# A change to a kernel

A Trainium2 kernel in raw Bass. Each change is traced through the code before it is run; then its result is given, and at the end why.

## The inputs

From the reference program:

~~~python
kernel_name = 'mk_xattn_seq_d1_seqx_r4_df9f0c'
_drawn_inputs = setup_inputs
def setup_inputs(seed: int=0):
    np.random.seed(seed)
    _w = jnp.asarray
    def _rec_inputs():
        import jax
        import jax.numpy as jnp
        _rk = jax.random.key(seed)
        x = -0.000296 + 1 * jax.random.normal(jax.random.fold_in(_rk, 1), (16, 256, 320), jnp.float32)
        _lenS = 256 - jax.random.randint(jax.random.fold_in(_rk, 7), (16,), 0, max(1, 256 // 4) + 1, jnp.int32)
        _lenS2 = 120 - jax.random.randint(jax.random.fold_in(_rk, 8), (16,), 0, max(1, 120 // 4) + 1, jnp.int32)
        _ctx_2048P = jax.random.normal(jax.random.fold_in(_rk, 11), (16, 16, 512), jnp.float32)
        _ctx_2048c = jax.random.dirichlet(jax.random.fold_in(_rk, 511), 0.3 * jnp.ones((16,), jnp.float32), (16, 120))
        _ctx_2048t = jnp.einsum('bsk,bkd->bsd', _ctx_2048c, _ctx_2048P)
        _ctx_2048t = _ctx_2048t * jax.lax.rsqrt(jnp.mean(jnp.square(_ctx_2048t)) + 1e-12) * 0.953939
        ctx_2048 = 0.00100794 + 0.99956 * (_ctx_2048t + 0.3 * jax.random.normal(jax.random.fold_in(_rk, 611), (16, 120, 512), jnp.float32))
        fside_S_0 = jax.random.uniform(jax.random.fold_in(_rk, 12), (256,), jnp.float32, 0.0, 0.999707)
        return (x, ctx_2048, fside_S_0)
    x, ctx_2048, fside_S_0 = _rec_inputs()
    def _L0_xattn_setup():
        import jax, jax.numpy as jnp
        import numpy as np
        import math
        HEADS = 20
        NUM_TOKENS = 4
        SEM_SCALE = 0.5
        IP_SCALE = 1.0
        TEXT_LEN = 77
        def _split_heads(x, B, H, D):
            return x.reshape(B, -1, H, D).transpose(0, 2, 1, 3)
        key = jax.random.key(seed)
        ks = jax.random.split(key, 10)
        B, S, C, CD = (4, 1024, 320, 512)
        def g(k, shape, std=1.0):
            return jax.random.normal(k, shape, dtype=jnp.float32) * std
        return {'hidden_states': g(ks[0], (B, S, C)), 'encoder_hidden_states': g(ks[1], (B, TEXT_LEN + NUM_TOKENS, CD)), 'spatial_mask': jax.random.uniform(ks[2], (S,), dtype=jnp.float32), 'Wq': g(ks[3], (C, C), 1.0 / math.sqrt(C)), 'Wk': g(ks[4], (CD, C), 1.0 / math.sqrt(CD)), 'Wv': g(ks[5], (CD, C), 1.0 / math.sqrt(CD)), 'Wk_ip': g(ks[6], (CD, C), 1.0 / math.sqrt(CD)), 'Wv_ip': g(ks[7], (CD, C), 1.0 / math.sqrt(CD)), 'Wout': g(ks[8], (C, C), 1.0 / math.sqrt(C)), 'bout': jnp.zeros((C,), dtype=jnp.float32)}
    _L0_xattn_all = _L0_xattn_setup()
    _L0_xattn_in = {k: v for k, v in _L0_xattn_all.items() if k in ('Wq', 'Wk', 'Wv', 'Wk_ip', 'Wv_ip', 'Wout', 'bout')}
    del _L0_xattn_all
    return {'x': x, 'ctx_2048': ctx_2048, 'fside_S_0': fside_S_0, 'L0_xattn_Wq': _L0_xattn_in['Wq'], 'L0_xattn_Wk': _L0_xattn_in['Wk'], 'L0_xattn_Wv': _L0_xattn_in['Wv'], 'L0_xattn_Wk_ip': _L0_xattn_in['Wk_ip'], 'L0_xattn_Wv_ip': _L0_xattn_in['Wv_ip'], 'L0_xattn_Wout': _L0_xattn_in['Wout'], 'L0_xattn_bout': _L0_xattn_in['bout']}
def setup_inputs(seed=0):
    import zlib
    import numpy as np
    out = dict(_drawn_inputs(seed))
    spreads = {'L0_xattn_bout': (0.0, 0.1)}
    factors = {}
    for name, (base, spread) in spreads.items():
        noise = np.random.default_rng([zlib.crc32(name.encode()), seed]).standard_normal(out[name].shape)
        drawn = base * np.exp(spread * noise) if base else spread * noise
        out[name] = jnp.asarray(drawn.astype(out[name].dtype))
    for name, factor in factors.items():
        out[name] = (out[name] * factor).astype(out[name].dtype)
    return out
~~~

## The kernel

This version passes the check below.

~~~python
from contextlib import ExitStack
import concourse.bass as bass
from concourse import mybir
F32 = mybir.dt.float32
BF16 = mybir.dt.bfloat16
U16 = mybir.dt.uint16
ALU = mybir.AluOpType
ACT = mybir.ActivationFunctionType
AX_X = mybir.AxisListType.X
B, S, C, CD = 16, 256, 320, 512
H = 20
D = C // H
T, N = 77, 43
TOK = T + N
P = 128
PAIRS = B // 2
Q2 = 2 * S
TOK2 = 2 * TOK
KC = CD // P
CH = [(0, 8), (1, 8), (2, 4)]
ROWS = [D * nh for _, nh in CH]
TILES = Q2 // P
HG = 4
G = H // HG
GB = 4
GROUPS = B // GB
SCALE = 1.0 / D ** 0.5
SEM_SCALE = 0.5
Q_PART = [0, 0, 0, 1, 1, 2]
K_PART = [0, 1, 2, 0, 1, 0]
SLOTS = len(Q_PART)
R_QK = SLOTS * D
R_SEM = R_QK
R_MAX = R_QK + 1
R_ALL = R_MAX + 6
VG = [(G + 1) // 2, G // 2]
IP0 = 2 * T
CHUNKS = VG[0]
STEPS = [(g, u) for c in range(CHUNKS) for u in range(2) for g in (2 * c, 2 * c + 1) if g < G]
N_PV = len(STEPS)
LAST_SUM = 2 * TILES
PAIR_AT = [0, 1, 2, 3, 4, 5, 6, 7]
LAST_AT = [3, 4, 5, 6]
QUERIES_AT = [0, 2, 4]
VALUES_AT = [1, 7, 9]
PROJECT_AT = [0, 1, 2, 3]
G_AT, L_AT, PT_AT, SEM_AT, LN_AT = 6, 6, 8, 9, 8
BIAS_AT = [5, 5, 6, 9]
START = "K K K Q0 K Q1 K Q2 G K K L K P K S K K K".split()
LH = P
N_ST = 2 * N_PV
NUMS_AT = [n for n, (g, u) in enumerate(STEPS) if g % 2 or g == G - 1]
C_ID = 0
C_COEF = C_ID + P
C_END = C_COEF + 4
B_ID = 0
B_SELT = B_ID + P
B_SELQ = B_SELT + TOK
B_END = B_SELQ + HG * N
def xattn_kernel(nc, xT, xr, ctxT, fside, wq, wk, wkip, wv, wout, bout, cf, cb, krows, out):
    ctx = ExitStack()
    with ctx:
        def sb(name, shape, dt):
            return ctx.enter_context(nc.sbuf_tensor(name, shape, dt))
        def sem(name):
            return ctx.enter_context(nc.semaphore(name))
        cfs = sb("cfs", [P, C_END], F32)
        cbs = sb("cbs", [P, B_END], BF16)
        wq_sb = sb("wq_sb", [P, 3, C], F32)
        wv_sb = sb("wv_sb", [P, KC, 2, C], F32)
        wout_sb = sb("wout_sb", [P, CHUNKS, C], F32)
        bias_sb = sb("bias_sb", [P, C], F32)
        mask_raw = sb("mask_raw", [P, S], F32)
        mask_sb = sb("mask_sb", [P, S], F32)
        ident = cfs[:, C_ID:C_ID + P]
        coef = cfs[:, C_COEF:C_END]
        ident_b = cbs[:, B_ID:B_ID + P]
        sel_t = cbs[:, B_SELT:B_SELT + TOK]
        sel_q = cbs[:, B_SELQ:B_END]
        weights_exps = sb("weights_exps", [P, 2 * KC * C], F32)
        wk_sb = weights_exps[:, 0:KC * C].rearrange("p (k n) -> p k n", k=KC)
        wkip_sb = weights_exps[:, KC * C:2 * KC * C].rearrange("p (k n) -> p k n", k=KC)
        row_exps = [weights_exps[:, 2 * HG * TOK * i:2 * HG * TOK * (i + 1)].rearrange("p (h t) -> p h t", t=TOK)
                    for i in range(2)]
        acc_exps = weights_exps[:, 4 * HG * TOK:5 * HG * TOK].rearrange("p (h t) -> p h t", t=TOK)
        ctx_hs_ob = sb("ctx_hs_ob", [P, 4 * KC * TOK2], F32)
        ctx_g = [ctx_hs_ob[:, 2 * KC * TOK2 * i:2 * KC * TOK2 * (i + 1)].rearrange("p (g k t) -> p g k t", g=2, k=KC)
                 for i in range(2)]
        hs = ctx_hs_ob[:, 0:CHUNKS * Q2].rearrange("p (g q) -> p g q", g=CHUNKS)
        ob = ctx_hs_ob[:, CHUNKS * Q2:CHUNKS * Q2 + TILES * C].rearrange("p (t n) -> p t n", t=TILES)
        v_ip = ctx_hs_ob[0:2 * N, CHUNKS * Q2 + TILES * C:CHUNKS * Q2 + TILES * C + 2 * CHUNKS * HG * 32].rearrange(
            "p (e h d) -> p e h d", e=2, d=32)
        rest = [sb(f"rest{i}", [P, Q2], F32) for i in range(2)]
        k_parts = sb("k_parts", [P, 3, 3, B * TOK], BF16)
        xT_sb = sb("xT_sb", [P, 3, Q2], F32)
        ctx_sb = [sb(f"ctx_sb{i}", [P, KC, TOK2], F32) for i in range(2)]
        xr_sb = sb("xr_sb", [P, TILES, C], F32)
        k_rest = [xr_sb[:, 2 * i:2 * i + 2, :].rearrange("p t n -> p (t n)") for i in range(2)]
        q_parts = sb("q_parts", [P, 3, 3, Q2], BF16)
        qpack = [sb(f"qpack{i}", [R_ALL, H, Q2], BF16) for i in range(2)]
        kpack = [sb(f"kpack{i}", [R_ALL, H, TOK2], BF16) for i in range(2)]
        v_sb = [[sb(f"v_sb{i}{u}", [TOK, 2, CHUNKS * HG, 32], F32) for u in range(2)] for i in range(2)]
        sempack = [sb(f"sempack{i}", [P, Q2], BF16) for i in range(2)]
        g_sb = [sb(f"g_sb{u}", [T, 3, N], F32) for u in range(2)]
        sem_low = sb("sem_low", [P, Q2], BF16)
        sem_hi = sb("sem_hi", [P, Q2], BF16)
        sem_mid = sem_hi
        sem_rest = sb("sem_rest", [P, Q2], F32)
        l_max = sb("l_max", [P, TILES], F32)
        l_den = sb("l_den", [P, TILES], F32)
        l_rec = sb("l_rec", [P, TILES], F32)
        l_exp = sb("l_exp", [P, TILES, T], F32)
        pT_sb = sb("pT_sb", [T, Q2], F32)
        m_neg = sb("m_neg", [P, 2, TILES * H], F32)
        z_sum = sb("z_sum", [P, 2, TILES * H], F32)
        z_ln = sb("z_ln", [P, 2, TILES * H], F32)
        m_rest = z_ln
        m_parts = sb("m_parts", [P, TILES, 3, 2, H], BF16)
        mT_sb = sb("mT_sb", [6 * H, Q2], BF16)
        pt = [sb(f"pt{i}", [TOK, HG, S], F32) for i in range(2)]
        def bank(name, banks=1):
            return ctx.enter_context(nc.psum_tensor(name, [P, 512 * banks], F32))
        PJ = [bank(f"PJ{i}") for i in range(2)]
        SQ2 = bank("SQ2", 2)
        SQ = [SQ2[:, 512 * i:512 * (i + 1)] for i in range(2)]
        LG = bank("LG")
        ST = [bank(f"ST{i}") for i in range(2)]
        NU = bank("NU")
        d_const, d_wk, d_wkip, d_wq, d_w, d_ctx_g = sem("d_const"), sem("d_wk"), sem("d_wkip"), sem("d_wq"), sem("d_w"), [sem("d_ctx_g0"), sem("d_ctx_g1")]
        d_xT, d_ctx, d_xr = sem("d_xT"), sem("d_ctx"), sem("d_xr")
        d_kpack = [sem(f"d_kpack{c}") for c in range(3)]
        d_qpack = [sem(f"d_qpack{c}") for c in range(3)]
        d_mrow, d_semrow, d_out = sem("d_mrow"), sem("d_semrow"), sem("d_out")
        k_mm, k_hi, k_rs, k_mid, k_low = (sem(n) for n in ("k_mm", "k_hi", "k_rs", "k_mid", "k_low"))
        q_mm, q_hi, q_rs, q_mid, q_low = (sem(n) for n in ("q_mm", "q_hi", "q_rs", "q_mid", "q_low"))
        v_mm, v_done, g_done = sem("v_mm"), sem("v_done"), sem("g_done")
        l_mm, l_maxed, l_exped, l_normed = sem("l_mm"), sem("l_maxed"), sem("l_exped"), sem("l_normed")
        l_recip = sem("l_recip")
        pT_mm, pT_done, sem_mm = sem("pT_mm"), sem("pT_done"), sem("sem_mm")
        s_hi, s_rest, s_mid, s_pack, s_low = (sem(n) for n in ("s_hi", "s_rest", "s_mid", "s_pack", "s_low"))
        sq_mm, sq_max, sq_sub, sq_exp = sem("sq_mm"), sem("sq_max"), sem("sq_sub"), sem("sq_exp")
        last_mm, last_max, g_mm = sem("last_mm"), sem("last_max"), sem("g_mm")
        sq_sum, sq_acc, ln_done = sem("sq_sum"), sem("sq_acc"), sem("ln_done")
        m_step, m_split, mT_mm, mT_done = sem("m_step"), sem("m_split"), sem("mT_mm"), sem("mT_done")
        st_mm, exped, masked, pv_mm, hs_done = sem("st_mm"), sem("exped"), sem("masked"), sem("pv_mm"), sem("hs_done")
        o_mm, o_done, xb_done = sem("o_mm"), sem("o_done"), sem("xb_done")
        mask_set, v_zero, d_v, parts_zero = (sem(n) for n in ("mask_set", "v_zero", "d_v", "parts_zero"))
        D_PACK = 16 * SLOTS
        ST_OF = [min(2 * 2 * 2 * (c + 1), N_ST) for c in range(3)]
        block = ctx.enter_context(nc.Block())
        def need(eng, s, value):
            if isinstance(value, int) and value <= 0:
                return
            eng.wait_ge(s, value)
        def output_bank(j, t):
            return [LG, SQ[0], SQ[1], PJ[0]][t] if isinstance(j, int) and j == PAIRS + 1 else LG
        def mask_on_vector(j):
            return isinstance(j, int) and j == PAIRS
        def mask_probs(eng, j, n):
            need(eng, exped, N_ST * (j - 1) + 2 * n + 2)
            eng.tensor_tensor(pt[n % 2][:, :, :], pt[n % 2][:, :, :],
                              mask_sb[0:TOK, :].unsqueeze(1).broadcast_to((TOK, HG, S)), ALU.mult).then_inc(masked, 1)
        def run(eng, iteration):
            iteration(0, 0, False, False, True, True)
            iteration(1, 1, False, True, True, True)
            with eng.Fori(0, PAIRS // 2 - 2) as i:
                iteration(2 * i + 2, 0, True, True, True, True)
                iteration(2 * i + 3, 1, True, True, True, True)
            iteration(PAIRS - 2, 0, True, True, True, True)
            iteration(PAIRS - 1, 1, True, True, True, False)
            iteration(PAIRS, 0, True, True, False, False)
            iteration(PAIRS + 1, 1, True, False, False, False)
        @block.sync
        def _(sp):
            sp.dma_start(ctx_g[0], ctxT[0:2].rearrange("g p k t -> p g k t")).then_inc(d_ctx_g[0], 16)
            for k in range(KC):
                sp.dma_start(wk_sb[:, k, :], wk[k]).then_inc(d_wk, 16)
            for k in range(KC):
                sp.dma_start(wkip_sb[:, k, :], wkip[k]).then_inc(d_wkip, 16)
            sp.dma_start(ctx_g[1], ctxT[2:4].rearrange("g p k t -> p g k t")).then_inc(d_ctx_g[1], 16)
            sp.dma_start(xT_sb[:], xT[0].rearrange("c p q -> p c q")).then_inc(d_xT, 16)
            sp.dma_start(wq_sb[:], wq.rearrange("(c p) n -> p c n", p=P)).then_inc(d_wq, 16)
            sp.dma_start(ctx_sb[0][:], ctxT[0]).then_inc(d_ctx, 16)
            sp.dma_start(cfs[:], cf).then_inc(d_const, 16)
            sp.dma_start(cbs[:].bitcast(U16), cb).then_inc(d_const, 16)
            for i in range(2):
                sp.dma_start(kpack[i][R_SEM:R_ALL, :, :].bitcast(U16), krows).then_inc(d_const, 16)
            sp.dma_start(mask_raw[:], fside.rearrange("(a s) -> a s", a=1).broadcast_to((P, S))).then_inc(d_const, 16)
            sp.dma_start(bias_sb[:], bout.rearrange("(a s) -> a s", a=1).broadcast_to((P, C))).then_inc(d_const, 16)
            sp.wait_ge(k_mm, 3)
            sp.dma_start(ctx_g[0], ctxT[4:6].rearrange("g p k t -> p g k t")).then_inc(d_ctx_g[0], 16)
            for k in range(KC):
                sp.dma_start(wv_sb[:, k, :], wv[k]).then_inc(d_w, 16)
            sp.dma_start(wout_sb[:], wout.rearrange("g p n -> p g n")).then_inc(d_w, 16)
            sp.wait_ge(k_low, 3)
            def pack(j, q, c):
                nh = CH[c][1]
                for s in range(SLOTS):
                    sp.dma_start(kpack[q ^ 1][D * s:D * (s + 1), 8 * c:8 * c + nh, :],
                                 k_parts[0:D * nh, c, K_PART[s], bass.ds(TOK2 * (j + 1), TOK2)]).then_inc(d_kpack[c], 16)
                need(sp, q_low, 3 * (j + 1) + c + 1)
                for s in range(SLOTS):
                    sp.dma_start(qpack[q ^ 1][D * s:D * (s + 1), 8 * c:8 * c + nh, :],
                                 q_parts[0:D * nh, c, Q_PART[s], :]).then_inc(d_qpack[c], 16)
            def sem_row(q):
                sp.dma_start(qpack[q ^ 1][R_SEM:R_SEM + 1, :, :],
                             sem_low[2 * N - 1:2 * N, :].unsqueeze(1).broadcast_to((1, H, Q2))).then_inc(d_semrow, 16)
            for c in range(3):
                pack(-1, 1, c)
            sp.wait_ge(k_mm, 6)
            sp.dma_start(ctx_g[1], ctxT[6:8].rearrange("g p k t -> p g k t")).then_inc(d_ctx_g[1], 16)
            sp.wait_ge(q_mm, 3)
            sp.dma_start(xT_sb[:], xT[1].rearrange("c p q -> p c q")).then_inc(d_xT, 16)
            sp.dma_start(ctx_sb[1][:], ctxT[1]).then_inc(d_ctx, 16)
            sp.wait_ge(s_low, 1)
            sem_row(1)
            sp.wait_ge(k_low, 3 * GROUPS)
            def iteration(j, q, fin, old, cur, nxt):
                more = nxt and (not isinstance(j, int) or j + 2 < PAIRS)
                if fin:
                    need(sp, o_done, TILES * (j - 1))
                    sp.dma_start(out[j - 2], ob).then_inc(d_out, 16)
                if old:
                    sp.dma_start(xr_sb[:], xr[j - 1]).then_inc(d_xr, 16)
                if cur:
                    need(sp, v_done, 3 * j + 1)
                    for u in range(2):
                        sp.dma_start(v_sb[q][u][T:TOK], v_ip[N * u:N * (u + 1)]).then_inc(d_v, 16)
                if nxt:
                    for c in range(3):
                        if c == 2:
                            if more:
                                need(sp, q_mm, 3 * (j + 2))
                                sp.dma_start(xT_sb[:], xT[j + 2].rearrange("c p q -> p c q")).then_inc(d_xT, 16)
                            if cur:
                                need(sp, mT_done, j + 1)
                                sp.dma_start(qpack[q][R_MAX:R_ALL, :, :], mT_sb[:, :]).then_inc(d_mrow, 16)
                        if old:
                            sp.wait_ge(st_mm, N_ST * (j - 1) + ST_OF[c])
                        elif cur:
                            sp.wait_ge(last_mm if c == 2 else sq_mm, 1 if c == 2 else 2)
                        pack(j, q, c)
                elif cur:
                    need(sp, mT_done, j + 1)
                    sp.dma_start(qpack[q][R_MAX:R_ALL, :, :], mT_sb[:, :]).then_inc(d_mrow, 16)
                if cur and more:
                    need(sp, v_mm, 3 * (j + 1))
                    sp.dma_start(ctx_sb[q][:], ctxT[j + 2]).then_inc(d_ctx, 16)
                if nxt:
                    need(sp, s_low, j + 2)
                    sem_row(q)
            run(sp, iteration)
            sp.wait_ge(d_out, 16 * PAIRS)
        @block.tensor
        def _(pe):
            def keys(n):
                g, c = divmod(n, 3)
                nr = ROWS[c]
                pe.wait_ge(d_ctx_g[g % 2], 16 * (g // 2 + 1))
                if n >= 2:
                    pe.wait_ge(k_rs, n - 1)
                ps = ST[n % 2][0:nr, 0:GB * TOK].rearrange("p (g b t) -> p g b t", g=2, b=2)
                for w, there, t0, t1, c0, c1 in ((wk_sb, d_wk, 0, T, 0, IP0), (wkip_sb, d_wkip, T, TOK, IP0, TOK2)):
                    if n == 0:
                        pe.wait_ge(there, 16 * KC)
                    cg = ctx_g[g % 2][:, :, :, c0:c1].rearrange("p g k (b t) -> p g k b t", b=2)
                    for k in range(KC):
                        mm = pe.matmul(ps[:, :, :, t0:t1], w[:, k, P * c:P * c + nr], cg[:, :, k, :, :],
                                       start=(k == 0), stop=(k == KC - 1), skip_group_check=True)
                mm.then_inc(k_mm, 1)
            def queries(j, c):
                nr = ROWS[c]
                if c == 0:
                    pe.wait_ge(d_xT, 16 * (j + 2))
                    need(pe, v_done, 3 * j)
                else:
                    need(pe, q_rs, 3 * (j + 1) + c)
                for k in range(3):
                    mm = pe.matmul(PJ[1][0:nr, :], wq_sb[:, k, P * c:P * c + nr], xT_sb[:, k, :],
                                   start=(k == 0), stop=(k == 2))
                mm.then_inc(q_mm, 1)
            def values(j, q, i, nxt):
                if i == 0:
                    need(pe, s_rest, j + 1)
                elif i == 1:
                    need(pe, q_rs, 3 * min(j + 2, PAIRS) if isinstance(j, int) else 3 * (j + 2))
                    need(pe, g_done, 2 * min(j + 2, PAIRS) if isinstance(j, int) else 2 * (j + 2))
                    need(pe, v_done, 3 * j)
                elif nxt:
                    need(pe, pT_done, j + 2)
                else:
                    need(pe, v_done, 3 * j + 2)
                b = PJ[1 if i else 0]
                t0, t1 = (T * (i - 1), T * i) if i else (IP0, TOK2)
                for k in range(KC):
                    mm = pe.matmul(b[0:t1 - t0, 0:C], ctx_sb[q][:, k, t0:t1], wv_sb[:, k, 0 if i else 1, :],
                                   start=(k == 0), stop=(k == KC - 1))
                mm.then_inc(v_mm, 1)
            def token_products(j, q):
                pe.wait_ge(d_ctx, 16 * (j + 2))
                need(pe, q_rs, 3 * (j + 2))
                for u in range(2):
                    for k in range(KC):
                        mm = pe.matmul(PJ[1][0:T, N * u:N * (u + 1)], ctx_sb[q ^ 1][:, k, T * u:T * (u + 1)],
                                       ctx_sb[q ^ 1][:, k, IP0 + N * u:IP0 + N * (u + 1)], start=(k == 0),
                                       stop=(k == KC - 1), skip_group_check=True)
                mm.then_inc(g_mm, 1)
            def text_logits(j, chunks, cur):
                if chunks[0] == 0 and cur:
                    need(pe, v_done, 3 * j + 1)
                if chunks[0] == 0:
                    need(pe, s_rest, j + 1)
                for c in chunks:
                    need(pe, q_low, 3 * (j + 1) + c + 1)
                    for t in range(TILES):
                        for a, b in zip(Q_PART, K_PART):
                            mm = pe.matmul(PJ[0][:, T * t:T * (t + 1)], q_parts[:, c, a, P * t:P * (t + 1)],
                                           k_parts[:, c, b, bass.ds(TOK2 * (j + 1) + TOK * (t // 2), T)],
                                           start=(t == 0 and c == 0 and a + b == 0),
                                           stop=(c == 2 and a == 2), skip_group_check=True)
                if chunks[-1] == 2:
                    mm.then_inc(l_mm, 1)
            def text_probs_T(j, cur):
                if cur:
                    need(pe, v_done, 3 * j + 2)
                need(pe, l_normed, j + 2)
                need(pe, g_done, 2 * (j + 2))
                for t in range(TILES):
                    mm = pe.transpose(PJ[1][0:T, P * t:P * (t + 1)], l_exp[:, t, :], ident)
                mm.then_inc(pT_mm, 1)
            def semantic(j):
                need(pe, pT_done, j + 2)
                need(pe, l_exped, TILES * (j + 2))
                for u in range(2):
                    mm = pe.matmul(PJ[0][:, S * u:S * (u + 1)], g_sb[u][:].rearrange("p r n -> p (r n)")[:, 0:P],
                                   pT_sb[:, S * u:S * (u + 1)], start=True, stop=True, skip_group_check=True)
                mm.then_inc(sem_mm, 1)
            def logits(j, q, t, g, b):
                for i in range(HG):
                    pe.matmul(b[:, LH * i:LH * i + TOK], qpack[q][0:R_QK, HG * g + i, P * t:P * (t + 1)],
                              kpack[q][0:R_QK, HG * g + i, TOK * (t // 2):TOK * (t // 2 + 1)],
                              start=(i == 0), stop=False, skip_group_check=True)
                ip = b[:, :].rearrange("p (h t) -> p h t", t=LH)[:, :, T:TOK]
                return pe.matmul(ip, sempack[q][:, P * t:P * (t + 1)], sel_q.rearrange("p (h n) -> p h n", h=HG),
                                 start=False, stop=True, skip_group_check=True)
            def rows(j, q, r):
                t, k = divmod(r, 2)
                if r == 0:
                    need(pe, s_pack, j + 1)
                    need(pe, mT_done, j)
                if t == 0:
                    pe.wait_ge(d_kpack[k], D_PACK * (j + 1))
                    pe.wait_ge(d_qpack[k], D_PACK * (j + 1))
                need(pe, sq_sub, LAST_SUM * j + r)
                logits(j, q, t, 2 * k, SQ[0])
                logits(j, q, t, 2 * k + 1, SQ[1]).then_inc(sq_mm, 1)
            def last_rows(j, q, t, fin):
                if t == 0:
                    pe.wait_ge(d_kpack[2], D_PACK * (j + 1))
                    pe.wait_ge(d_qpack[2], D_PACK * (j + 1))
                if fin and LAST_AT[t] <= PROJECT_AT[-1] + 1:
                    need(pe, o_done, TILES * (j - 2) + sum(p <= LAST_AT[t] for p in PROJECT_AT))
                need(pe, sq_acc, TILES * j + t)
                logits(j, q, t, G - 1, LG).then_inc(last_mm, 1)
            def maxima_T(j):
                need(pe, m_split, j + 1)
                need(pe, sq_sub, LAST_SUM * (j + 1))
                for t in range(TILES):
                    mm = pe.transpose(SQ[0].bitcast(BF16)[0:6 * H, P * t:P * (t + 1)],
                                      m_parts[:, t].rearrange("p a k h -> p (a k h)"), ident_b)
                mm.then_inc(mT_mm, 1)
            def columns(j, q, n):
                g, u = STEPS[n]
                if n == 0:
                    need(pe, d_mrow, 16 * j)
                    need(pe, d_semrow, 16 * j)
                for i in range(2):
                    need(pe, exped, N_ST * (j - 1) + 2 * n + i - 1)
                    pe.matmul(ST[i][0:TOK, :].rearrange("p (h q) -> p h q", h=2), sel_t,
                              sempack[q ^ 1][:, S * u:S * (u + 1)].unsqueeze(1).broadcast_to((P, 2, S)),
                              start=True, stop=False, skip_group_check=True)
                    for k in range(2):
                        h = HG * g + 2 * i + k
                        mm = pe.matmul(ST[i][0:TOK, S * k:S * (k + 1)], kpack[q ^ 1][:, h, TOK * u:TOK * (u + 1)],
                                       qpack[q ^ 1][:, h, S * u:S * (u + 1)],
                                       start=False, stop=(k == 1), skip_group_check=True)
                    mm.then_inc(st_mm, 1)
            def value_products(j, q, n):
                g, u = STEPS[n]
                c, e = divmod(g, 2)
                need(pe, masked, N_PV * (j - 1) + n + 1)
                if n == 0:
                    need(pe, d_v, 16 * 2 * j)
                    need(pe, v_done, 3 * j)
                if e == 0:
                    need(pe, hs_done, 2 * CHUNKS * (j - 1) + 2 * c + u)
                for i in range(HG):
                    mm = pe.matmul(NU[32 * i:32 * (i + 1), 0:S], v_sb[q ^ 1][u][:, e, HG * c + i, :], pt[n % 2][:, i, :],
                                   start=(e == 0), stop=(n in NUMS_AT), skip_group_check=True)
                mm.then_inc(pv_mm, 1)
            def project(j, t, cur):
                if t == 0:
                    need(pe, hs_done, 2 * CHUNKS * (j - 1))
                    if not isinstance(j, int) or j <= PAIRS:
                        need(pe, sq_acc, TILES * j)
                b = output_bank(j, t)
                if b is LG or t == 0:
                    need(pe, o_done, TILES * (j - 2) + t)
                if cur:
                    need(pe, sq_acc, TILES * j + sum(s < PROJECT_AT[t] for s in LAST_AT))
                for c in range(CHUNKS):
                    mm = pe.matmul(b[:, 0:C], hs[:, c, P * t:P * (t + 1)], wout_sb[:, c, :],
                                   start=(c == 0), stop=(c == CHUNKS - 1))
                mm.then_inc(o_mm, 1)
            n = 0
            for item in START:
                if item == "K":
                    keys(n)
                    n += 1
                elif item[0] == "Q":
                    if item == "Q0":
                        pe.wait_ge(d_wq, 16)
                    queries(-1, int(item[1]))
                elif item == "G":
                    token_products(-1, 1)
                elif item == "L":
                    pe.wait_ge(k_low, 3)
                    pe.wait_ge(parts_zero, 2)
                    text_logits(-1, (0, 1, 2), False)
                elif item == "P":
                    pe.wait_ge(d_const, 16 * 6)
                    text_probs_T(-1, False)
                elif item == "S":
                    semantic(-1)
            pe.wait_ge(d_w, 16 * (1 + KC))
            pe.wait_ge(k_low, 3 * GROUPS)
            def iteration(j, q, fin, old, cur, nxt):
                for n in range(N_PV):
                    if nxt and n == QUERIES_AT[0]:
                        queries(j, 0)
                    if cur and n in PAIR_AT:
                        rows(j, q, PAIR_AT.index(n))
                    if fin and n == PROJECT_AT[0]:
                        project(j, 0, cur)
                    if old:
                        columns(j, q, n)
                    if fin and n in PROJECT_AT[1:]:
                        project(j, PROJECT_AT.index(n), cur)
                    if nxt and n == SEM_AT:
                        semantic(j)
                    if old and n == N_PV - 1:
                        value_products(j, q, n - 1)
                    if cur and n in VALUES_AT:
                        values(j, q, VALUES_AT.index(n), nxt)
                    if nxt and n in QUERIES_AT[1:]:
                        queries(j, QUERIES_AT.index(n))
                    if nxt and n == G_AT:
                        token_products(j, q)
                    if nxt and n == L_AT - 1:
                        text_logits(j, (0, 1), cur)
                    if nxt and n == L_AT:
                        text_logits(j, (2,), cur)
                    if nxt and n == PT_AT:
                        text_probs_T(j, cur)
                    if old and 0 < n < N_PV - 1:
                        value_products(j, q, n - 1)
                    if cur and n in LAST_AT:
                        last_rows(j, q, LAST_AT.index(n), fin)
                if old:
                    value_products(j, q, N_PV - 1)
                if cur:
                    maxima_T(j)
            run(pe, iteration)
        @block.scalar
        def _(act):
            act.preload_act_table_set("natural_log_exp_and_others")
            def keys(n):
                g, c = divmod(n, 3)
                nr, at = ROWS[c], slice(GB * TOK * g, GB * TOK * (g + 1))
                act.wait_ge(k_mm, n + 1)
                act.activation(k_parts[0:nr, c, 0, at], ST[n % 2][0:nr, 0:GB * TOK], ACT.Copy).then_inc(k_hi, 1)
                act.wait_ge(k_rs, n + 1)
                act.activation(k_parts[0:nr, c, 1, at], k_rest[n % 2][0:nr, 0:GB * TOK], ACT.Copy).then_inc(k_mid, 1)
            def q_high(j, c):
                nr = ROWS[c]
                need(act, q_mm, 3 * (j + 1) + c + 1)
                need(act, d_qpack[c], D_PACK * (j + 1))
                need(act, l_mm, j + 1)
                act.activation(q_parts[0:nr, c, 0, :], PJ[1][0:nr, :], ACT.Copy, scale=SCALE).then_inc(q_hi, 1)
            def q_middle(j, c):
                nr = ROWS[c]
                need(act, q_rs, 3 * (j + 1) + c + 1)
                act.activation(q_parts[0:nr, c, 1, :], rest[c % 2][0:nr, :], ACT.Copy).then_inc(q_mid, 1)
            def softmax_exp(j, n):
                if n >= 2:
                    need(act, pv_mm, N_PV * (j - 1) + n - 1)
                for i in range(2):
                    need(act, st_mm, N_ST * (j - 1) + 2 * n + i + 1)
                    act.activation(pt[n % 2][:, 2 * i:2 * i + 2, :].rearrange("p h q -> p (h q)"), ST[i][0:TOK, :],
                                   ACT.Exp).then_inc(exped, 1)
            def row_exp(j, r):
                need(act, sq_sub, LAST_SUM * j + r + 1)
                act.activation(row_exps[r % 2][:, :, :], row_exps[r % 2][:, :, :], ACT.Exp).then_inc(sq_exp, 1)
            def last_exp(j, t):
                need(act, last_max, TILES * j + t + 1)
                need(act, sq_acc, TILES * j + t)
                for i in range(HG):
                    for kind, t0, t1 in ((0, 0, T), (1, T, TOK)):
                        at = H * t + HG * (G - 1) + i
                        done = act.activation(acc_exps[:, i, t0:t1], LG[:, LH * i + t0:LH * i + t1], ACT.Exp,
                                              bias=m_neg[:, kind, at:at + 1], accum_out=z_sum[:, kind, at:at + 1])
                done.then_inc(sq_acc, 1)
            def products_out(j, n):
                g, u = STEPS[n]
                need(act, pv_mm, N_PV * (j - 1) + n + 1)
                if n == NUMS_AT[0]:
                    need(act, o_mm, TILES * (j - 2) + 2)
                if n == NUMS_AT[1]:
                    need(act, o_mm, TILES * (j - 1))
                act.activation(hs[:, g // 2, S * u:S * (u + 1)], NU[:, 0:S], ACT.Copy).then_inc(hs_done, 1)
            def g_out(j, u):
                need(act, g_mm, j + 2)
                need(act, sem_mm, j + 1)
                act.activation(g_sb[u][:], PJ[1][0:T, N * u:N * (u + 1)].unsqueeze(1).broadcast_to((T, 3, N)), ACT.Copy,
                               scale=SCALE * SEM_SCALE).then_inc(g_done, 1)
            def text_exp(j):
                need(act, l_maxed, j + 2)
                need(act, l_normed, j + 1)
                for t in range(TILES):
                    act.activation(l_exp[:, t, :], PJ[0][:, T * t:T * (t + 1)], ACT.Exp, bias=l_max[:, t:t + 1],
                                   accum_out=l_den[:, t:t + 1]).then_inc(l_exped, 1)
            def text_probs_out(j):
                need(act, pT_mm, j + 2)
                need(act, sem_mm, j + 1)
                act.activation(pT_sb[:, :], PJ[1][0:T, :], ACT.Copy).then_inc(pT_done, 1)
            def sem_high(j):
                need(act, sem_mm, j + 2)
                need(act, s_pack, j + 1)
                need(act, s_low, j + 1)
                act.activation(sem_hi[:, :], PJ[0][:, :], ACT.Copy).then_inc(s_hi, 1)
            def sem_middle(j):
                need(act, s_rest, j + 2)
                act.activation(sem_mid[:, :], sem_rest[:, :], ACT.Copy).then_inc(s_mid, 1)
            n = 0
            for item in START:
                if item == "K":
                    keys(n)
                    n += 1
                elif item[0] == "Q":
                    q_high(-1, int(item[1]))
                    q_middle(-1, int(item[1]))
                elif item == "G":
                    g_out(-1, 0)
                    g_out(-1, 1)
                elif item == "L":
                    text_exp(-1)
                elif item == "P":
                    text_probs_out(-1)
                elif item == "S":
                    sem_high(-1)
                    sem_middle(-1)
            def iteration(j, q, fin, old, cur, nxt):
                for n in range(N_PV):
                    if nxt and n == QUERIES_AT[0]:
                        q_high(j, 0)
                    if old and n - 2 in NUMS_AT:
                        products_out(j, n - 2)
                    if cur and n - 1 in LAST_AT[:-1]:
                        last_exp(j, LAST_AT.index(n - 1))
                    if old:
                        softmax_exp(j, n)
                    if nxt and n - 1 in QUERIES_AT:
                        q_middle(j, QUERIES_AT.index(n - 1))
                    if nxt and n == L_AT + 1:
                        text_exp(j)
                    if cur and n - 1 == LAST_AT[-1]:
                        last_exp(j, TILES - 1)
                    if nxt and n == G_AT:
                        g_out(j, 0)
                        g_out(j, 1)
                    if cur and n in PAIR_AT:
                        row_exp(j, PAIR_AT.index(n))
                    if nxt and n in QUERIES_AT[1:]:
                        q_high(j, QUERIES_AT.index(n))
                    if nxt and n == PT_AT:
                        text_probs_out(j)
                    if cur and n == LN_AT:
                        need(act, sq_sum, LAST_SUM * (j + 1))
                        need(act, sq_acc, TILES * (j + 1))
                        need(act, m_split, j)
                        act.activation(z_ln[:, :, :], z_sum[:, :, :], ACT.Ln).then_inc(ln_done, 1)
                    if nxt and n == SEM_AT:
                        sem_high(j)
                    if old and n == N_PV - 1:
                        products_out(j, n - 1)
                    if nxt and n == SEM_AT:
                        sem_middle(j)
                if old:
                    products_out(j, N_PV - 1)
                if cur:
                    need(act, mT_mm, j + 1)
                    need(act, d_mrow, 16 * j)
                    act.activation(mT_sb[:, :], SQ[0].bitcast(BF16)[0:6 * H, 0:Q2], ACT.Copy).then_inc(mT_done, 1)
            run(act, iteration)
        @block.vector
        def _(dve):
            def keys(n):
                g, c = divmod(n, 3)
                nr = ROWS[c]
                dve.wait_ge(k_hi, n + 1)
                need(dve, k_low, n - 1)
                dve.tensor_tensor(k_rest[n % 2][0:nr, 0:GB * TOK], ST[n % 2][0:nr, 0:GB * TOK],
                                  k_parts[0:nr, c, 0, GB * TOK * g:GB * TOK * (g + 1)], ALU.subtract).then_inc(k_rs, 1)
            def heads(t, g0, g1):
                return slice(H * t + HG * g0, H * t + HG * g1)
            def maxima(b, at, done):
                b = b[:, :].rearrange("p (h t) -> p h t", t=LH)
                dve.tensor_reduce(m_neg[:, 0, at], b[:, :, 0:T], AX_X, ALU.max, negate=True)
                dve.tensor_reduce(m_neg[:, 1, at], b[:, :, T:TOK], AX_X, ALU.max, negate=True).then_inc(done, 1)
            def row_max(j, r):
                t, k = divmod(r, 2)
                need(dve, sq_mm, LAST_SUM * j + r + 1)
                if r == 0:
                    need(dve, m_split, j)
                at = heads(t, 2 * k, 2 * k + 2)
                maxima(SQ2, at, sq_max)
                need(dve, sq_max, LAST_SUM * j + r + 1)
                if r >= 2:
                    need(dve, sq_sum, LAST_SUM * j + r - 1)
                b = SQ2[:, :].rearrange("p (h t) -> p h t", t=LH)
                for kind, t0, t1 in ((0, 0, T), (1, T, TOK)):
                    done = dve.tensor_tensor(row_exps[r % 2][:, :, t0:t1], b[:, :, t0:t1],
                                             m_neg[:, kind, at].unsqueeze(2).broadcast_to((P, 2 * HG, t1 - t0)), ALU.add)
                done.then_inc(sq_sub, 1)
            def last_row_max(j, t):
                need(dve, last_mm, TILES * j + t + 1)
                maxima(LG, heads(t, G - 1, G), last_max)
            def row_sum(j, r):
                t, k = divmod(r, 2)
                need(dve, sq_exp, LAST_SUM * j + r + 1)
                if r == 0:
                    need(dve, ln_done, j)
                at = heads(t, 2 * k, 2 * k + 2)
                dve.tensor_reduce(z_sum[:, 0, at], row_exps[r % 2][:, :, 0:T], AX_X, ALU.add)
                dve.tensor_reduce(z_sum[:, 1, at], row_exps[r % 2][:, :, T:TOK], AX_X, ALU.add).then_inc(sq_sum, 1)
            def split_maxima(j):
                def by_tile(a):
                    return a[:, :, :].rearrange("p k (t h) -> p t k h", t=TILES)
                need(dve, ln_done, j + 1)
                need(dve, mT_mm, j)
                dve.tensor_tensor(m_neg[:, :, :], m_neg[:, :, :], z_ln[:, :, :], ALU.subtract).then_inc(m_step, 1)
                need(dve, m_step, 4 * j + 1)
                dve.tensor_copy(m_parts[:, :, 0], by_tile(m_neg)).then_inc(m_step, 1)
                need(dve, m_step, 4 * j + 2)
                dve.tensor_tensor(by_tile(m_rest), by_tile(m_neg), m_parts[:, :, 0], ALU.subtract).then_inc(m_step, 1)
                need(dve, m_step, 4 * j + 3)
                dve.tensor_copy(m_parts[:, :, 1], by_tile(m_rest)).then_inc(m_step, 1)
                need(dve, m_step, 4 * j + 4)
                dve.tensor_tensor(m_parts[:, :, 2], by_tile(m_rest), m_parts[:, :, 1], ALU.subtract).then_inc(m_split, 1)
            def q_remainder(j, c):
                nr = ROWS[c]
                need(dve, q_hi, 3 * (j + 1) + c + 1)
                need(dve, q_low, 3 * (j + 1) + c - 1)
                dve.scalar_tensor_tensor(rest[c % 2][0:nr, :], PJ[1][0:nr, :], SCALE, q_parts[0:nr, c, 0, :],
                                         ALU.mult, ALU.subtract).then_inc(q_rs, 1)
            def values_out(j, q, i):
                v = v_sb[q][i - 1][0:T] if i else v_ip
                b = PJ[1 if i else 0]
                if i == 0:
                    need(dve, d_v, 16 * 2 * j)
                    need(dve, pv_mm, N_PV * (j - 1))
                need(dve, v_mm, 3 * j + i + 1)
                for e in range(2):
                    n, at = HG * VG[e], HG * VG[0] * D * e
                    done = dve.tensor_copy(v[:, e, 0:n, D * e:D * (e + 1)],
                                           b[0:v.shape[0], at:at + n * D].rearrange("p (h d) -> p h d", d=D))
                done.then_inc(v_done, 1)
            def output(j, t):
                if t == 0:
                    need(dve, d_out, 16 * (j - 2))
                need(dve, xb_done, TILES * (j - 2) + t + 1)
                need(dve, o_mm, TILES * (j - 2) + t + 1)
                dve.tensor_tensor(ob[:, t, :], output_bank(j, t)[:, 0:C], xr_sb[:, t, :], ALU.add).then_inc(o_done, 1)
            def text_max(j):
                need(dve, l_mm, j + 2)
                dve.tensor_reduce(l_max[:, :], PJ[0][:, 0:TILES * T].rearrange("p (t k) -> p t k", t=TILES), AX_X,
                                  ALU.max, negate=True).then_inc(l_maxed, 1)
            def text_norm(j):
                need(dve, l_exped, TILES * (j + 2))
                dve.reciprocal(l_rec[:, :], l_den[:, :]).then_inc(l_recip, 1)
                need(dve, l_recip, j + 2)
                need(dve, pT_mm, j + 1)
                dve.tensor_tensor(l_exp[:, :, :], l_exp[:, :, :],
                                  l_rec[:, :].unsqueeze(2).broadcast_to((P, TILES, T)), ALU.mult).then_inc(l_normed, 1)
            def sem_parts(j, q, old):
                need(dve, s_hi, j + 2)
                need(dve, s_pack, j + 1)
                need(dve, s_low, j + 1)
                dve.scalar_tensor_tensor(sem_rest[:, :], sem_hi[:, :], coef[:, 0:1], PJ[0][:, :], ALU.mult,
                                         ALU.add).then_inc(s_rest, 1)
                need(dve, s_mid, j + 2)
                need(dve, s_rest, j + 2)
                if old:
                    need(dve, st_mm, N_ST * j)
                dve.scalar_tensor_tensor(sempack[q ^ 1][:, :], sem_mid[:, :], coef[:, 1:2], sem_rest[:, :],
                                         ALU.mult, ALU.add).then_inc(s_pack, 1)
            n = 0
            for item in START:
                if item == "K":
                    keys(n)
                    n += 1
                elif item[0] == "Q":
                    q_remainder(-1, int(item[1]))
                elif item == "G":
                    dve.wait_ge(d_const, 16 * 6)
                    dve.tensor_scalar(mask_sb[:, :], mask_raw[:, :], coef[:, 3:4], coef[:, 2:3], ALU.mult,
                                      ALU.add).then_inc(mask_set, 1)
                elif item == "L":
                    text_max(-1)
                    text_norm(-1)
                elif item == "S":
                    sem_parts(-1, 1, False)
            def iteration(j, q, fin, old, cur, nxt):
                for n in range(N_PV):
                    if mask_on_vector(j):
                        mask_probs(dve, j, n)
                    if cur and n - 1 in PAIR_AT:
                        row_sum(j, PAIR_AT.index(n - 1))
                    if nxt and n - 1 in QUERIES_AT:
                        q_remainder(j, QUERIES_AT.index(n - 1))
                    if nxt and n == L_AT + 1:
                        text_max(j)
                    if cur and n in PAIR_AT:
                        row_max(j, PAIR_AT.index(n))
                    if fin and n in PROJECT_AT:
                        output(j, PROJECT_AT.index(n))
                    if nxt and n == L_AT + 1:
                        text_norm(j)
                    if cur and n == LN_AT + 1:
                        split_maxima(j)
                    if nxt and n == SEM_AT:
                        sem_parts(j, q, old)
                    if cur and n in VALUES_AT:
                        values_out(j, q, VALUES_AT.index(n))
                    if cur and n in LAST_AT:
                        last_row_max(j, LAST_AT.index(n))
            dve.wait_ge(k_low, 3 * GROUPS)
            dve.wait_ge(v_zero, 5)
            dve.wait_ge(mask_set, 1)
            run(dve, iteration)
        @block.gpsimd
        def _(pool):
            pool.memset(k_parts[ROWS[2]:P, 2, :, :], 0.0).then_inc(parts_zero, 1)
            pool.memset(q_parts[ROWS[2]:P, 2, :, :], 0.0).then_inc(parts_zero, 1)
            pool.wait_ge(parts_zero, 2)
            for i in range(2):
                for u in range(2):
                    pool.memset(v_sb[i][u][:], 0.0).then_inc(v_zero, 1)
            def keys(n):
                g, c = divmod(n, 3)
                nr, at = ROWS[c], slice(GB * TOK * g, GB * TOK * (g + 1))
                pool.wait_ge(k_mid, n + 1)
                pool.tensor_tensor(k_parts[0:nr, c, 2, at], k_rest[n % 2][0:nr, 0:GB * TOK], k_parts[0:nr, c, 1, at],
                                   ALU.subtract).then_inc(k_low, 1)
            def q_lower(j, c):
                nr = ROWS[c]
                need(pool, q_mid, 3 * (j + 1) + c + 1)
                pool.tensor_tensor(q_parts[0:nr, c, 2, :], rest[c % 2][0:nr, :], q_parts[0:nr, c, 1, :],
                                   ALU.subtract).then_inc(q_low, 1)
            def sem_lower(j):
                need(pool, s_mid, j + 2)
                need(pool, d_semrow, 16 * (j + 1))
                pool.tensor_tensor(sem_low[:, :], sem_rest[:, :], sem_mid[:, :], ALU.subtract).then_inc(s_low, 1)
            n = 0
            for item in START:
                if item == "K":
                    keys(n)
                    n += 1
                elif item[0] == "Q":
                    q_lower(-1, int(item[1]))
                elif item == "S":
                    sem_lower(-1)
            pool.wait_ge(k_mm, 3 * GROUPS)
            pool.memset(v_ip, 0.0).then_inc(v_zero, 1)
            pool.wait_ge(v_zero, 5)
            pool.wait_ge(d_const, 16 * 6)
            pool.wait_ge(mask_set, 1)
            def iteration(j, q, fin, old, cur, nxt):
                for n in range(N_PV):
                    if old and not mask_on_vector(j):
                        mask_probs(pool, j, n)
                    if nxt and n - 1 in QUERIES_AT:
                        q_lower(j, QUERIES_AT.index(n - 1))
                    if nxt and n == SEM_AT:
                        sem_lower(j)
                    if old:
                        for t in range(TILES):
                            if BIAS_AT[t] == n:
                                need(pool, d_xr, 16 * j)
                                pool.tensor_tensor(xr_sb[:, t, :], xr_sb[:, t, :], bias_sb[:, :],
                                                   ALU.add).then_inc(xb_done, 1)
            run(pool, iteration)
def constants():
    import numpy as np
    f = np.zeros((P, C_END), np.float32)
    f[:, C_ID:C_ID + P] = np.eye(P)
    f[N:, C_COEF] = -1.0
    f[2 * N:, C_COEF + 1] = -1.0
    f[0:T, C_COEF + 2] = 1.0
    f[T:, C_COEF + 3] = 1.0
    b = np.zeros((P, B_END), np.float32)
    b[:, B_ID:B_ID + P] = np.eye(P)
    for r in range(P):
        b[r, B_SELT + T + r % N] = 1.0
        for i in range(HG):
            b[r, B_SELQ + N * i + r % N] = 1.0
    k = np.zeros((R_ALL - R_SEM, H, 2, TOK), np.float32)
    k[0, :, :, TOK - 1] = 1.0
    for part in range(3):
        k[1 + 2 * part, :, :, 0:T] = 1.0
        k[2 + 2 * part, :, :, T:TOK] = 1.0
    return f, (b.view(np.uint32) >> 16).astype(np.uint16), (
        k.reshape(-1, H, TOK2).view(np.uint32) >> 16).astype(np.uint16)
def kernel(**inputs):
    import numpy as np
    import concourse.bacc as bacc
    from concourse.bass_utils import run_bass_kernel_spmd
    a = {k: np.asarray(v) for k, v in inputs.items()}
    def by_chunk(w):
        return np.concatenate([w[:, P * c:P * c + D * nh].reshape(-1, nh, D).transpose(0, 2, 1).reshape(-1, D * nh)
                               for c, nh in CH], 1)
    x = a["x"]
    xT = x.reshape(PAIRS, Q2, C).transpose(0, 2, 1)
    xT = np.pad(xT, ((0, 0), (0, 3 * P - C), (0, 0))).reshape(PAIRS, 3, P, Q2)
    xr = x.reshape(PAIRS, TILES, P, C).transpose(0, 2, 1, 3)
    tokens = a["ctx_2048"].reshape(PAIRS, 2, TOK, CD)
    tokens = np.concatenate([tokens[:, :, 0:T].reshape(PAIRS, IP0, CD), tokens[:, :, T:].reshape(PAIRS, 2 * N, CD)], 1)
    ctxT = tokens.reshape(PAIRS, TOK2, KC, P).transpose(0, 3, 2, 1)
    wv = np.stack([a["L0_xattn_Wv"], a["L0_xattn_Wv_ip"]], 1)
    wv = wv.reshape(CD, 2, G, HG * D)
    wv = np.concatenate([wv[:, :, 0::2], wv[:, :, 1::2]], 2)
    wo = np.pad(a["L0_xattn_Wout"].reshape(G, HG, D, C), ((0, 2 * CHUNKS - G), (0, 0), (0, 0), (0, 0)))
    wo = wo.reshape(CHUNKS, 2, HG, D, C).transpose(0, 2, 1, 3, 4).reshape(CHUNKS, P, C)
    f, b, k = constants()
    arrays = {
        "xT": xT, "xr": xr, "ctxT": ctxT, "fside": a["fside_S_0"],
        "wq": np.pad(by_chunk(a["L0_xattn_Wq"]), ((0, 3 * P - C), (0, 0))),
        "wk": by_chunk(a["L0_xattn_Wk"]).reshape(KC, P, C),
        "wkip": by_chunk(a["L0_xattn_Wk_ip"]).reshape(KC, P, C),
        "wv": wv.reshape(KC, P, 2, C), "wout": wo, "bout": a["L0_xattn_bout"],
        "cf": f, "cb": b, "krows": k,
    }
    arrays = {n: np.ascontiguousarray(v) for n, v in arrays.items()}
    nc = bacc.Bacc("TRN2", target_bir_lowering=False, num_devices=1)
    args = [nc.dram_tensor(n, v.shape, mybir.dt.from_np(v.dtype), kind="ExternalInput").ap()
            for n, v in arrays.items()]
    out = nc.dram_tensor("out", (PAIRS, P, TILES, C), F32, kind="ExternalOutput").ap()
    xattn_kernel(nc, *args, out)
    r = run_bass_kernel_spmd(nc, [arrays], core_ids=[0])
    return r.results[0]["out"].transpose(0, 2, 1, 3).reshape(B, S, C)
~~~

## The check

Each version is built for the chip and then run in the instruction-level simulator with its race detector on. The run must end, and the outputs must be finite and agree with the reference within bounds. A version can fail by a data race, a semaphore race, a deadlock, NaN or inf, wrong values, a read of memory that it has not written, or a refusal by the build. The simulator fills memory that was never written with NaN and refuses most reads of bytes that still belong to an earlier tile.

## Change 1, to the kernel above

~~~diff
--- before.py
+++ after.py
@@ -42,7 +42,7 @@
 PAIR_AT = [0, 1, 2, 3, 4, 5, 6, 7]
 LAST_AT = [3, 4, 5, 6]
 QUERIES_AT = [0, 2, 4]
-VALUES_AT = [1, 7, 9]
+VALUES_AT = [1, 7, 8]
 PROJECT_AT = [0, 1, 2, 3]
 G_AT, L_AT, PT_AT, SEM_AT, LN_AT = 6, 6, 8, 9, 8
 BIAS_AT = [5, 5, 6, 9]
~~~

### Trace

1. The diff has one hunk: `VALUES_AT = [1, 7, 9]` becomes `[1, 7, 8]`. The list is read in the tensor iteration (`values(j, q, VALUES_AT.index(n), nxt)`) and in the vector iteration (`values_out(j, q, VALUES_AT.index(n))`). Entry 2 is the text values of the pair's second batch, so it touches PSUM bank `PJ[1]`, `v_sb[q][1]`, and the semaphores `v_mm`, `v_done` and `pT_done`. No shape, size or tensor changes.

2. Range of the index. H = 20 and HG = 4 give G = 5 and CHUNKS = 3. STEPS has 4 + 4 + 2 = 10 entries, so N_PV = 10 and n runs 0 to 9. Steps 7 and 8 are distinct and in range. `index` still gives 1 at n = 7 and 2 at n = 8, so each value group is issued once per iteration. The counts of 3 `v_mm` and 3 `v_done` per iteration stay as they were.

3. New tensor queue order for j = 0, q = 0 (`iteration(0, 0, False, False, True, True)`, so fin and old are False, cur and nxt True).
   - n = 6: token_products, then text_logits (2,). last_rows t = 3 follows.
   - n = 7: rows 7, then values(0, 0, 1).
   - n = 8: values(0, 0, 2) from `if cur and n in VALUES_AT`, and only afterwards text_probs_T from `if nxt and n == PT_AT`, as PT_AT = 8.
   - n = 9: semantic, from `if nxt and n == SEM_AT`.
   Formerly values 2 came at n = 9, after both text_probs_T at 8 and semantic.

4. What does values 2 wait for? With i = 2 and nxt True the branch is `need(pe, pT_done, j + 2)`, so the tensor queue waits for `pT_done >= 2` at j = 0.

5. Who increments `pT_done`? Only the scalar function text_probs_out: `act.activation(pT_sb[:, :], PJ[1][0:T, :], ACT.Copy).then_inc(pT_done, 1)`. It is called once in START at item "P" with j = -1, giving `pT_done` = 1. In iteration 0 the second call stands at n = 8 (`n == PT_AT`) and first waits `need(act, pT_mm, j + 2)`, that is `pT_mm >= 2`.

6. Who increments `pT_mm`? Only text_probs_T: `mm.then_inc(pT_mm, 1)`. START's "P" gives 1. The second increment is the text_probs_T(0) that now stands behind values(0, 0, 2) on the tensor queue. Could it be overtaken? The wait is a `wait_ge` on the tensor stream itself, ahead of text_probs_T's instructions. The Trainium skill states that TensorE reorders only by pulling LDWEIGHTS ahead, and that MATMULs stay in program order. The transposes therefore cannot pass the wait. The cycle is: values 2 waits for `pT_done` = 2, which needs `pT_mm` = 2, which comes from text_probs_T(0) behind values 2. Nothing else breaks it.

7. Could a stray extra increment satisfy it? START holds one "P" and one "S", and no loop adds another call. `pT_done` is exactly 1 when iteration 0 begins, against a need of 2.

8. Is the wait reached, or does an earlier one fail? The work up to n = 7 is unchanged. values(0, 0, 1) needs `q_rs >= 6` and `g_done >= 4`. q_remainder runs on the vector queue at n = 1, 3 and 5, and g_out runs on the scalar queue at n = 6, after token_products. Both precede any new wait. On the vector queue, values_out at n = 7 gives `v_done` = 2, and values_out 2 at n = 8 then waits for `v_mm >= 3`, which never comes. Vector work for steps up to 7 is ahead of it and unaffected, so the tensor queue does arrive at values 2.

9. Consequences on the other queues. The scalar queue stops at text_probs_out(0) waiting for `pT_mm` 2, so its Ln at n = 8 is not issued. The vector queue stops at n = 8, so split_maxima at n = 9 never starts. `s_low` and `mT_done` then stall sync, and gpsimd waits in sem_lower for `s_mid`.

10. Other effects of the move. In the last cur iteration, j = 7 with nxt False, the branch is `need(pe, v_done, 3 * j + 2)`, that is 23, met by values_out 1 at n = 7; the earlier place would be sound there, but that iteration is not reached. With the wait kept, values 2 never writes `PJ[1]` over unread transposes, so no bank conflict or wrong value comes ahead of the stop.

11. Weighing: one fault, certain on every schedule, in the first iteration. The tensor queue waits for a copy of a transpose that it has itself still to issue. The forecast is a deadlock, with no data race or bad value expected first.

Verdict before the run: it deadlocks (chance of passing: 2 in 100).

### Result

The version deadlocked.

~~~text
DeadlockException: Deadlock detected!
simulate(): machine quiescent with 28 timeline(s) still parked — deadlock:
  core 0 I-1071: parked on SemWait { wait: SyncWait { sync_type: semaphore, id: 138, ant_name: Some("pT_done"), wait_mode: sem_ge_imm, wait_value: Some(2), wait_reg: None }, receive_overhead_ns: 29 }
  core 0 I-160: parked on SemWait { wait: SyncWait { sync_type: semaphore, id: 158, ant_name: Some("mT_done"), wait_mode: sem_ge_imm, wait_value: Some(1), wait_reg: None }, receive_overhead_ns: 0 }
  core 0 I-3881: parked on SemWait { wait: SyncWait { sync_type: semaphore, id: 137, ant_name: Some("pT_mm"), wait_mode: sem_ge_imm, wait_value: Some(2), wait_reg: None }, receive_overhead_ns: 4 }
  core 0 I-5146: parked on SemWait { wait: SyncWait { sync_type: semaphore, id: 129, ant_name: Some("v_mm"), wait_mode: sem_ge_imm, wait_value: Some(3), wait_reg: None }, receive_overhead_ns: 7 }
[cut]
~~~

## Trying a fix

Step 6 found this fault: I-1071 is values 2 parked on pT_done at 2, and I-3881 is text_probs_out parked on pT_mm at 2. A repair must issue text_probs_T before values at step 8, keeping VALUES_AT and every wait.

~~~diff
--- before.py
+++ after.py
@@ -451,6 +451,4 @@
                     if old and n == N_PV - 1:
                         value_products(j, q, n - 1)
-                    if cur and n in VALUES_AT:
-                        values(j, q, VALUES_AT.index(n), nxt)
                     if nxt and n in QUERIES_AT[1:]:
                         queries(j, QUERIES_AT.index(n))
@@ -463,4 +461,6 @@
                     if nxt and n == PT_AT:
                         text_probs_T(j, cur)
+                    if cur and n in VALUES_AT:
+                        values(j, q, VALUES_AT.index(n), nxt)
                     if old and 0 < n < N_PV - 1:
                         value_products(j, q, n - 1)
~~~

At step 8 the transposes now precede the pT_done wait, and the scalar copy needs no later tensor work. Steps 1 and 7 have no intervening calls, so their order stays. The counts of v_mm and v_done are unchanged. The new risk is values_out 2 running before split_maxima and sem_parts on the vector queue; both still have their own waits, and PJ[0] reuse still waits for s_rest. A pass is likely. Chance of passing: 93 in 100.

The patched version passed the check.

The run confirms that issuing the transposes ahead of `values` breaks the cycle; the patched version was not run on a chip. The patch cures the fault with no added wait and keeps `VALUES_AT = [1, 7, 8]`. It gives up the work, such as `columns(j, q, 9)`, that stood between the transposes and the wait for their copy. `PT_AT` = 7 is another place to mend, not run.

## Why change 1 failed

A queue cannot wait for something that depends on its own later instruction; the rule comes from the code's in-order tensor stream. Before the change, the transposes were issued in trip 8 and the wait for their copy came in trip 9, so the step constants alone kept the order. A chip would hang too, as the Trainium skill's page on debugging hangs names unsatisfiable semaphore waits as a cause; not run.

The trace in hindsight. The forecast was right, and step 6 decided it. The result also bears out steps 4, 5 and 8.

Step 9 is loose: "`s_low` and `mT_done` then stall sync". In iteration 0 the sync queue meets `need(sp, mT_done, j + 1)` before pack 2, and `need(sp, s_low, j + 2)` only after it, so `mT_done` alone stalls it, as I-160 shows. Its claim that gpsimd waits for `s_mid` agrees with the code, but the printed part of the message does not show it. Step 10's reading of iteration 7 was out of reach in the failing version; the patched version keeps that early place and passed.

To carry over. When a step constant moves an instruction to another trip of a hand-ordered queue, check whether its wait depends, directly or through other queues, on an instruction that the same queue now issues later, in that trip or in a later one.
